# A change to a kernel

A Trainium2 kernel in raw Bass. Each change is traced through the code before it is run; then its result is given, and at the end why.

## The inputs

From the reference program:

~~~python
kernel_name = 'mk_decoder_postln_d1_seqx_r2_d1cd95'
~~~

The reference program's inputs, by name, type and shape:

~~~text
x: float32 [4, 1024, 512]
ctx_1024: float32 [4, 1024, 512]
L0_attn_wq: float32 [512, 1024]
L0_attn_wk: float32 [512, 1024]
L0_attn_wv: float32 [512, 1024]
L0_attn_wo: float32 [1024, 512]
L0_attn_rel_emb: float32 [32, 16]
L0_xattn_Wq: float32 [512, 512]
L0_xattn_bq: float32 [512]
L0_xattn_Wk: float32 [512, 512]
L0_xattn_bk: float32 [512]
L0_xattn_Wv: float32 [512, 512]
L0_xattn_bv: float32 [512]
L0_xattn_Er: float32 [1024, 32]
L0_ffn_Wg: float32 [512, 16]
L0_ffn_bg: float32 [16]
L0_ffn_w1: float32 [16, 512, 512]
L0_ffn_b1: float32 [16, 1]
L0_ffn_w2: float32 [16, 512, 512]
L0_ffn_b2: float32 [16, 1]
L0_ffn_w3: float32 [16, 512, 512]
L0_ffn_b3: float32 [16, 1]
~~~

## The kernel

This version passes the check below. Parts that the changes do not touch are left out, as marked.

~~~python
from contextlib import ExitStack
import numpy as np
import concourse.bass as bass
from concourse import mybir
F32 = mybir.dt.float32
F32R = mybir.dt.float32r
U32 = mybir.dt.uint32
ALU = mybir.AluOpType
ACT = mybir.ActivationFunctionType
AX = mybir.AxisListType
P = 128
S, D = 1024, 512
DC = D // P
ST = S // P
HALF = 512
HEADS = 16
DKV = 64
PAIRS = HEADS // 2
INNER = HEADS * DKV
IC = INNER // P
BUCKETS = 32
LINE = 2 * S
TOEP = 2 * S - P
DH = 32
QUADS = HEADS * DH // P
HPQ = P // DH
TP = 2 * ST
QG = 2 * P
GROUPS = TP // 4
XT = HPQ * ST
XV = QUADS * ST
CHUNKS = [(t, n) for t in range(ST) for n in range(0, P * (t + 1), HALF)]
NCH = len(CHUNKS)
UNITS = [(qd, t, hs) for qd in range(QUADS) for t in range(ST)
         for hs in ([(0, 1, 2, 3)] if t < ST // 2 else [(0, 1), (2, 3)])]
NU = len(UNITS)
FIRST = [sum(len(u[2]) for u in UNITS[:i]) for i in range(NU + 1)]
TURNS = [-(-len(hs) * (t + 1) // 4) for _, t, hs in UNITS]
TURN0 = [sum(TURNS[:i]) for i in range(NU + 1)]
LAST = [max(i for i, u in enumerate(UNITS) if u[:2] == (v // ST, v % ST)) for v in range(XV)]
XSCALE = float(DH) ** -0.5
E, TOPK = 16, 128
EPS = 1e-5
BIG = 3.0e38
EXTRA = 2
WXN = 3 * DC * P + EXTRA
def decoder_layer(nc, x, xT, cT, wqkv, wo, rel, onehot, wx, bv, erT, wg, bg, w1, b1, w2, b2, w3, b3,
                  row_base, ident_in, out):
    B = x.shape[0]
    ROWS = B * E
    with ExitStack() as ctx:
        def dram(name, shape):
            return nc.dram_tensor(name, shape, F32, kind="Internal").ap()
        lines_d = dram("lines_d", [HEADS, LINE])
        rows_d = dram("rows_d", [HEADS, P, LINE])
        skew_d = dram("skew_d", [XV, HPQ * P * S])
        x2_d = dram("x2_d", [B * S, D])
        y_d = dram("y_d", [B * S, D])
        logit_d = dram("logit_d", [B, E, S])
        def sem(name):
            return ctx.enter_context(nc.semaphore(name))
        psum = ctx.enter_context(nc.psum_tensor("psum", [P, 8, HALF], F32))
        SLOT = [psum[:, 0:2, :].rearrange("p a n -> p (a n)"), psum[:, 2:4, :].rearrange("p a n -> p (a n)")]
        PT = [psum[:, 4, :], psum[:, 5, :]]
        OB = [psum[:, 6, :], psum[:, 7, :]]
        TURN = [psum[:, 4, :], psum[:, 5, :], psum[:, 6, :]]
        OSUM = psum[:, 7, 0:2 * P]
        const_loaded = sem("const_loaded")
        line_made = sem("line_made")
        line_copied = sem("line_copied")
        line_stored = sem("line_stored")
        xt_loaded = sem("xt_loaded")
        xr_loaded = sem("xr_loaded")
        wo_loaded = sem("wo_loaded")
        ct_loaded = sem("ct_loaded")
        w_loaded = sem("w_loaded")
        wx_loaded = [sem(f"wx_loaded{i}") for i in range(QUADS)]
        table_loaded = [sem("table_a_loaded"), sem("table_b_loaded")]
        xt_free = sem("xt_free")
        w_free = sem("w_free")
        wx_free = sem("wx_free")
        wo_free = sem("wo_free")
        ct_free = sem("ct_free")
        table_free = [sem("table_a_free"), sem("table_b_free")]
        q_projected = sem("q_projected")
        k_projected = sem("k_projected")
        v_for_act = sem("v_for_act")
        v_for_dve = sem("v_for_dve")
        xq_projected = sem("xq_projected")
        xkv_projected = sem("xkv_projected")
# ... lines 91 to 132 left out
        def sbp(name, shape, dt=F32):
            return ctx.enter_context(nc.sbuf_tensor(name, shape, dt))
        ident = sbp("ident", [P, P])
        wg_sb = sbp("wg_sb", [P, DC, E])
        bg_sb = sbp("bg_sb", [E, 1])
        bias1 = sbp("bias1", [P, E])
        bias2 = sbp("bias2", [P, E])
        bias3 = sbp("bias3", [P, E])
        base_sb = sbp("base_sb", [B * E, 1])
        stats = sbp("stats", [P, ST, 6])
        mv = sbp("mv", [P, ST, 2])
# ... lines 144 to 148 left out
        def sb(name, shape, dt=F32):
            return attn.enter_context(nc.sbuf_tensor(name, shape, dt))
        xt = sb("xt", [P, DC, S])
        xr = sb("xr", [P, ST, D])
        wct = sb("wct", [P, DC * S])
        wo_sb = wct[:, :].rearrange("p (c n) -> p c n", c=IC)
        ct = wct[:, :].rearrange("p (c n) -> p c n", c=DC)
        w_all = sb("w_all", [P, WXN])
        w_sb = w_all[:, 0:3 * DC * P].rearrange("p (a c n) -> p a c n", a=3, c=DC)
        table = [sb("table_a", [P, TOEP]), sb("table_b", [P, TOEP])]
        wx_sb = [w_all[:, :], table[0][:, 0:WXN], table[1][:, 0:WXN], w_all[:, :]]
        wxw = [w[:, 0:3 * DC * P].rearrange("p (a c n) -> p a c n", a=3, c=DC) for w in wx_sb]
        xq = sb("xq", [P, QUADS, S])
# ... lines 162 to 182 left out
        er_sb = sb("er_sb", [P, S])
        bv_sb = sb("bv_sb", [P, D])
        lg = sc[1][0:E, :]
        HEAD = (slice(0, DKV), slice(DKV, P))
        rel_sb = sc[0][0:BUCKETS, 0:HEADS]
        onehot_sb = big[0:BUCKETS, 0:2, :].rearrange("p a n -> p (a n)").rearrange("p (c n) -> p c n", c=4)
        line_sb = big[0:HEADS, 2:4, :].rearrange("p a n -> p (a n)").rearrange("p (c n) -> p c n", c=4)
        block = attn.enter_context(nc.Block())
        def width(t):
            return P * (t + 1)
        def span(u, i):
            w = S if len(UNITS[u][2]) == 2 else HALF
            return slice(w * i, w * i + width(UNITS[u][1]))
        def probs_t(j):
            h, t = j % 2, j // 2
            return pts[:, 2 * (t // 2 % 2) + h, :, P * (t % 2):P * (t % 2) + P]
        SCORES = psum[:, 0:4, :].rearrange("p a n -> p (a n)")
        OT, OTURNED = psum[:, 7, 0:P], psum[:, 7, P:2 * P]
        CONSTS = [(ident[:, :], ident_in), (wg_sb[:, :, :], wg.rearrange("(c p) e -> p c e", p=P)),
                  (bg_sb[:, :], bg.rearrange("(e a) -> e a", a=1)),
                  (bias1[:, :], b1.rearrange("e a -> a e").to_broadcast([P, E])),
                  (bias2[:, :], b2.rearrange("e a -> a e").to_broadcast([P, E])),
                  (bias3[:, :], b3.rearrange("e a -> a e").to_broadcast([P, E])),
                  (base_sb[:, :], row_base), (bv_sb[:, :], bv.rearrange("(a d) -> a d", a=1).to_broadcast([P, D])),
                  (rel_sb, rel), (onehot_sb, onehot.rearrange("b (c n) -> b c n", c=4))] + \
                 [(er_sb[DH * i:DH * i + DH, :], erT) for i in range(HPQ)]
        NCONST = 16 * len(CONSTS)
        @block.sync
        def _(sp):
            with nc.allow_non_contiguous_dma(reason="small constants"):
                for dst, src in CONSTS:
                    sp.dma_start(dst, src).then_inc(const_loaded, 16)
            sp.wait_ge(line_copied, 1)
            sp.dma_start(lines_d, line_sb.rearrange("h c n -> h (c n)")).then_inc(line_stored, 16)
            for free in (xt_free, w_free, *table_free):
                sp.sem_inc(free, 1)
            sp.sem_inc(wo_free, 1)
            with sp.Fori(0, B) as b:
                sp.wait_ge(xt_free, 1)
                sp.sem_inc(xt_free, -1)
                sp.dma_start(xt[:, :, :], xT[bass.ds(b, 1), :, :].rearrange("a p n -> (a p) n")
                             .rearrange("p (c n) -> p c n", c=DC)).then_inc(xt_loaded, 16)
                sp.dma_start(xr[:, :, :], x[bass.ds(b, 1), :, :].rearrange("a (t p) d -> p (a t) d", p=P)
                             ).then_inc(xr_loaded, 16)
                sp.wait_ge(wo_free, 1)
                sp.sem_inc(wo_free, -1)
                sp.dma_start(wo_sb, wo.rearrange("(c p) n -> p c n", p=P)).then_inc(wo_loaded, 16)
                with sp.Fori(0, PAIRS) as hp:
                    sp.wait_ge(w_free, 1)
                    sp.sem_inc(w_free, -1)
                    sp.dma_start(w_all[:, 0:3 * DC * P],
                                 wqkv[bass.ds(hp, 1), :, :].rearrange("a p n -> (a p) n")
                                 ).then_inc(w_loaded, 16)
                    sp.wait_ge(line_stored, 16 * (HEADS + 1))
                    for i in range(2):
                        sp.wait_ge(table_free[i], 1)
                        sp.sem_inc(table_free[i], -1)
                        base = rows_d[bass.ds(2 * hp + i, 1), :, :].rearrange("a p n -> a (p n)")
                        skewed = base[:, P - 1:P - 1 + P * (LINE - 1)].rearrange("a (p n) -> (a p) n", n=LINE - 1)
                        sp.dma_start(table[i][:, :], skewed[:, 0:TOEP]).then_inc(table_loaded[i], 16)
                def load_wx(qd, free):
                    sp.wait_ge(free, 1)
                    sp.sem_inc(free, -1)
                    sp.dma_start(wx_sb[qd], wx[qd]).then_inc(wx_loaded[qd], 16)
                load_wx(0, w_free)
                load_wx(1, table_free[0])
                load_wx(2, table_free[1])
                sp.wait_ge(ct_free, 1)
                sp.sem_inc(ct_free, -1)
                sp.dma_start(ct, cT[bass.ds(b, 1), :, :].rearrange("a p n -> (a p) n")
                             .rearrange("p (c n) -> p c n", c=DC)).then_inc(ct_loaded, 16)
                def load_skewed(u):
                    qd, t, heads = UNITS[u]
                    v, w, nh = qd * ST + t, width(t), len(heads)
                    if u >= 4:
                        sp.wait_ge(max_ready, FIRST[u - 3])
                    sp.wait_ge(rel_stored[v % 3], 16 * (v // 3 + 1))
                    at = skew_d[v, P * w * heads[0] + P - 1:P * w * heads[0] + P]
                    src = bass.AP(tensor=at.tensor, offset=at.offset, ap=[[w - 1, P], [P * w, nh], [1, w]])
                    sp.dma_start(skw[u % 4].rearrange("p (h n) -> p h n", h=nh)[:, :, 0:w], src
                                 ).then_inc(skew_loaded[u % 4], 16)
                for v in range(XV):
# ... lines 265 to 274 left out
                            load_skewed(u)
                for u in range(4, NU):
                    load_skewed(u)
                sp.wait_ge(x2_ready, 1)
                sp.sem_inc(x2_ready, -1)
                for i in range(3):
                    sp.sem_inc(rel_stored[i], -16 * len(range(i, XV, 3)))
                for dst in (x2_d, y_d):
                    sp.dma_start(dst[bass.ds(b * S, S), :].rearrange("(t p) d -> p t d", p=P), xr[:, :, :]
                                 ).then_inc(x2_stored, 16)
                sp.wait_ge(logits_out, 1)
                sp.sem_inc(logits_out, -1)
                sp.dma_start(logit_d[bass.ds(b, 1), :, :].rearrange("a e n -> (a e) n"), lg
                             ).then_inc(x2_stored, 16)
                sp.wait_ge(x2_stored, 48)
                sp.sem_inc(x2_stored, -48)
        @block.gpsimd
        def _(pool):
            with pool.Fori(0, B) as b:
                with pool.Fori(0, PAIRS):
                    for k in range(TP):
                        pool.wait_ge(sums_inverted, k + 1)
                        pool.tensor_scalar(sc[k % 4][:, :], sc[k % 4][:, :], pinv[:, k % 4:k % 4 + 1], 1.0,
                                           ALU.mult, ALU.mult).then_inc(probs_scaled, 1)
                    pool.sem_inc(sums_inverted, -TP)
                def mask_future(u):
                    _, t, heads = UNITS[u]
                    pool.wait_ge(skew_loaded[u % 4], 16 * (u // 4 + 1))
                    near = skw[u % 4].rearrange("p (h n) -> p h n", h=len(heads))[:, :, P * t:P * t + P]
                    pool.affine_select(out=near, in_=near, compare_op=ALU.is_ge, fill=-BIG, base=0,
                                       pattern=[[0, len(heads)], [-1, P]], channel_multiplier=1
                                       ).then_inc(masked, 1)
                def add_output(v):
                    pool.wait_ge(ot_scaled, v + 1)
                    cols = xr[:, v % ST, P * (v // ST):P * (v // ST) + P]
                    pool.tensor_tensor(cols, o_part[:, v % 4, :], cols, ALU.add).then_inc(x_added, 1)
                for u in range(NU + 6):
                    if u < NU:
                        mask_future(u)
                    for v in range(XV):
                        if LAST[v] + 5 == u:
                            add_output(v)
                for i in range(4):
                    pool.sem_inc(skew_loaded[i], -16 * (NU // 4))
        @block.scalar
        def _(act):
            def exp_tile(k, tile, least, total, release=None):
                act.wait_ge(max_ready, k + 1)
                if release is not None:
                    act.sem_inc(release, 1)
                act.activation(tile, tile, ACT.Exp, bias=least, scale=-1.0, accum_out=total
                               ).then_inc(probs_ready, 1)
            def root_of_variance():
                act.wait_ge(var_ready, 1)
                act.sem_inc(var_ready, -1)
                act.activation(root[:, :], veps[:, :], ACT.Sqrt).then_inc(root_ready, 1)
            def even_transposes():
                for t in range(0, ST, 2):
                    act.wait_ge(pt_for_act, t // 2 + 1)
                    act.copy(xt[:, :, P * t:P * t + P], PT[0].rearrange("p (c n) -> p c n", c=DC)
                             ).then_inc(pt_by_act, 1)
                act.sem_inc(pt_for_act, -(ST // 2))
            act.wait_ge(line_made, 1)
            act.copy(line_sb, psum[0:HEADS, 0:4, :]).then_inc(line_copied, 1)
            act.wait_ge(line_stored, 16)
            for h in range(HEADS):
                act.dma_start(rows_d[h], lines_d[h:h + 1, :].to_broadcast([P, LINE])).then_inc(line_stored, 16)
            act.wait_ge(const_loaded, NCONST)
            with act.Fori(0, B):
                def copy_q():
                    act.wait_ge(q_projected, 1)
                    act.sem_inc(q_projected, -1)
                    act.copy(qf[:, :], SLOT[0]).then_inc(q_ready, 1)
                def copy_turned(t, h):
                    j = 2 * t + h
                    act.wait_ge(pt_for_act, j + 1)
                    act.copy(probs_t(j)[:, 0:4, :], TURN[2 * j % 3].rearrange("p (c n) -> p c n", c=4)).then_inc(pt_by_act, 1)
                def store_o(hp, g):
                    act.wait_ge(o_ready, g + 1)
                    act.copy(big[:, bass.ds(hp, 1), QG * g:QG * g + QG].rearrange("p a n -> p (a n)"),
                             OSUM).then_inc(o_free, 1)
                def exponentials(t):
                    for h in range(2):
                        k = 2 * t + h
                        exp_tile(k, sc[k % 4][:, :], nmax[:, k % 4:k % 4 + 1], psums[:, k % 4:k % 4 + 1],
                                 release=slot_read)
                        if t == ST - 1:
                            act.sem_inc(table_free[h], 1)
                def soften(hp, more):
                    exponentials(0)
                    act.wait_ge(v_for_act, 1)
                    act.sem_inc(v_for_act, -1)
                    act.copy(vt[:, 0:4, :], PT[0].rearrange("p (t d) -> p t d", t=4)).then_inc(v_by_act, 1)
                    exponentials(1)
                    copy_turned(0, 0)
                    copy_turned(0, 1)
                    for t in range(2, ST):
# ... lines 372 to 374 left out
                        if t >= 4 and t % 2 == 0:
                            store_o(hp, (t - 4) // 2)
                    store_o(hp, GROUPS - 2)
                    if more:
                        copy_q()
                    copy_turned(ST - 1, 0)
                    copy_turned(ST - 1, 1)
                    store_o(hp, GROUPS - 1)
                    act.sem_inc(max_ready, -TP)
                    act.sem_inc(pt_for_act, -TP)
                    act.sem_inc(o_ready, -GROUPS)
                copy_q()
                with act.Fori(0, PAIRS - 1) as pair:
                    soften(pair, True)
                soften(PAIRS - 1, False)
                root_of_variance()
                even_transposes()
                def copy_xq(qd):
                    act.wait_ge(xq_projected, qd + 1)
                    act.activation(xq[:, qd, :], SLOT[(3 * qd - 2) % 2 if qd else 0], ACT.Identity,
                                   bias=wx_sb[qd][:, WXN - 2:WXN - 1]).then_inc(xq_ready, 1)
                def copy_rel(qd, j):
                    t, n = CHUNKS[j]
                    v, m = qd * ST + t, min(HALF, width(t) - n)
                    act.wait_ge(rel_for_act, NCH * qd + j + 1)
                    if v >= 3:
                        act.wait_ge(rel_stored[v % 3], 16 * (v // 3))
                    act.copy(relb[v % 3][:, 0:2, n:n + m], psum[:, 4:6, 0:m]).then_inc(rel_by_act, 1)
                copy_xq(0)
                for qd in range(QUADS):
# ... lines 405 to 410 left out
                def copy_xturned(u, g):
                    _, t, heads = UNITS[u]
                    m, v = TURN0[u] + g, UNITS[u][0] * ST + t
                    n = P * min(4, len(heads) * (t + 1) - 4 * g)
                    at = P * (heads[0] * (t + 1) + 4 * g)
                    act.wait_ge(pt_for_act, m // 2 + 1)
                    act.copy(ptx[v % 2][:, at:at + n], TURN[m % 3][:, 0:n]).then_inc(pt_by_act, 1)
                def copy_ot(v):
                    act.wait_ge(ot_ready, v + 1)
                    act.copy(ot_sb[:, v % 2, :], OT).then_inc(ot_copied, 1)
                def xexp(u, i):
                    k = FIRST[u] + i
                    exp_tile(k, scx[u % 2][:, span(u, i)], xmax[:, k:k + 1], xsum[:, k:k + 1])
                for i in range(2):
                    act.wait_ge(rel_stored[i], 16 * len(range(i, XV, 3)))
                for u in range(NU + 4):
                    for v in range(XV):
                        if LAST[v] + 3 == u:
                            copy_ot(v)
                    for part in range(2):
# ... lines 431 to 435 left out
                        if u < NU:
                            nh = len(UNITS[u][2]) // 2
                            for i in range(nh * part, nh * part + nh):
                                xexp(u, i)
# ... lines 440 to 445 left out
        def _(dve):
            def done(ins):
                ins.then_inc(dve_self, 1)
                dve.wait_ge(dve_self, 1)
                dve.sem_inc(dve_self, -1)
            def normalize_rows():
                for t in range(ST):
                    ins = dve.bn_aggr(mv[:, t, :], stats[:, t, :])
                done(ins)
                dve.tensor_scalar(veps[:, :], mv[:, :, 1], EPS, None, ALU.add).then_inc(var_ready, 1)
                dve.wait_ge(root_ready, 1)
                dve.sem_inc(root_ready, -1)
                done(dve.reciprocal(inv[:, :], root[:, :]))
                done(dve.tensor_tensor(inv[:, :], inv[:, :], veps[:, :], ALU.mult))
                done(dve.tensor_tensor(root[:, :], root[:, :], inv[:, :], ALU.add))
                done(dve.tensor_scalar(root[:, :], root[:, :], 0.5, None, ALU.mult))
                done(dve.reciprocal(rstd[:, :], root[:, :]))
                for t in range(ST):
                    dve.tensor_scalar(xr[:, t, :], xr[:, t, :], mv[:, t, 0:1], rstd[:, t:t + 1],
                                      ALU.subtract, ALU.mult).then_inc(norm_ready, 1)
            def odd_transposes():
                for t in range(1, ST, 2):
                    dve.wait_ge(pt_for_dve, t // 2 + 1)
                    dve.tensor_copy(xt[:, :, P * t:P * t + P], PT[1].rearrange("p (c n) -> p c n", c=DC)
                                    ).then_inc(pt_by_dve, 1)
                dve.sem_inc(pt_for_dve, -(ST // 2))
            dve.wait_ge(const_loaded, NCONST)
            with dve.Fori(0, B):
                def copy_k():
                    dve.wait_ge(k_projected, 1)
                    dve.sem_inc(k_projected, -1)
                    dve.tensor_copy(kf[:, :], SLOT[1]).then_inc(k_ready, 1)
                def add_bias(t, h):
                    k = 2 * t + h
                    if t == 0:
                        dve.wait_ge(table_loaded[h], 16)
                        dve.sem_inc(table_loaded[h], -16)
                    dve.wait_ge(scores_ready, k + 1)
                    off = P * (ST - 1 - t)
                    dve.tensor_tensor_reduce(sc[k % 4][:, :], SLOT[h], table[h][:, off:off + S], -1.0,
                                             BIG, ALU.add, ALU.min, nmax[:, k % 4:k % 4 + 1]
                                             ).then_inc(max_ready, 1)
                def invert_sum(t, h):
                    k = 2 * t + h
                    dve.wait_ge(probs_ready, k + 1)
                    dve.reciprocal(pinv[:, k % 4:k % 4 + 1], psums[:, k % 4:k % 4 + 1]
                                   ).then_inc(sums_inverted, 1)
                def copy_turned(t, h):
                    j = 2 * t + h
                    dve.wait_ge(pt_for_dve, j + 1)
                    dve.tensor_copy(probs_t(j)[:, 4:8, :], TURN[(2 * j + 1) % 3].rearrange("p (c n) -> p c n", c=4)
                                    ).then_inc(pt_by_dve, 1)
# ... lines 498 to 525 left out
                copy_k()
                with dve.Fori(0, PAIRS - 1):
                    add_biases(True)
                add_biases(False)
                dve.wait_ge(xr_loaded, 16)
                dve.sem_inc(xr_loaded, -16)
                for t in range(ST):
                    dve.wait_ge(y_ready, t + 1)
                    done(dve.tensor_tensor(xr[:, t, :], SLOT[t % 2][:, 0:D], xr[:, t, :], ALU.add))
                    dve.sem_inc(y_added, 1)
                    ins = dve.bn_stats(stats[:, t, :], xr[:, t, :])
                done(ins)
                dve.sem_inc(y_ready, -ST)
                normalize_rows()
                odd_transposes()
                def copy_xk(qd, i):
                    r = 3 * qd + (2 if qd + 1 < QUADS else 1)
                    dve.wait_ge(xkv_projected, i)
                    dve.tensor_scalar(xk[:, qd, :], SLOT[r % 2], wx_sb[qd][:, WXN - 1:WXN], None, ALU.add
                                      ).then_inc(xkv_ready, 1)
                def copy_xv(qd, i):
                    r = 3 * qd + (3 if qd + 1 < QUADS else 2)
                    dve.wait_ge(xkv_projected, i)
                    bias = bv_sb[:, P * qd:P * qd + P].rearrange("p (a n) -> p a n", a=1).to_broadcast([P, ST, P])
                    dve.tensor_tensor(xv[:, qd, :, :], SLOT[r % 2].rearrange("p (t n) -> p t n", t=ST), bias, ALU.add
                                      ).then_inc(xkv_ready, 1)
                def copy_rel(qd, j):
                    t, n = CHUNKS[j]
                    v, m = qd * ST + t, min(HALF, width(t) - n)
                    dve.wait_ge(rel_for_dve, NCH * qd + j + 1)
                    if v >= 3:
                        dve.wait_ge(rel_stored[v % 3], 16 * (v // 3))
                    dve.tensor_copy(relb[v % 3][:, 2:4, n:n + m], psum[:, 6:8, 0:m]).then_inc(rel_by_dve, 1)
                for qd in range(QUADS):
                    k_at = 7 if qd + 1 < QUADS else 3
# ... lines 561 to 568 left out
                def add_relative(u, i):
                    k = FIRST[u] + i
                    at = span(u, i)
                    dve.wait_ge(scores_ready, k + 1)
                    dve.wait_ge(masked, u + 1)
                    dve.tensor_tensor_reduce(scx[u % 2][:, at], SCORES[:, at], skw[u % 4][:, at], -XSCALE, BIG,
                                             ALU.add, ALU.min, xmax[:, k:k + 1]).then_inc(max_ready, 1)
                def copy_xturned(u, g):
                    _, t, heads = UNITS[u]
                    m, v = TURN0[u] + g, UNITS[u][0] * ST + t
                    n = P * min(4, len(heads) * (t + 1) - 4 * g)
                    at = P * (heads[0] * (t + 1) + 4 * g)
                    dve.wait_ge(pt_for_dve, m // 2 + 1)
                    dve.tensor_copy(ptx[v % 2][:, at:at + n], TURN[m % 3][:, 0:n]).then_inc(pt_by_dve, 1)
                def invert_xsums(v):
                    dve.wait_ge(probs_ready, FIRST[LAST[v] + 1])
                    dve.reciprocal(xinv[:, HPQ * v:HPQ * v + HPQ], xsum[:, HPQ * v:HPQ * v + HPQ]
                                   ).then_inc(xsums_inverted, 1)
                def scale_output(v):
                    dve.wait_ge(ot_turned, v + 1)
                    dve.wait_ge(xsums_inverted, v + 1)
                    if v >= 4:
                        dve.wait_ge(x_added, v - 3)
                    scale = xinv[:, HPQ * v:HPQ * v + HPQ].rearrange("p (h a) -> p h a", a=1).to_broadcast([P, HPQ, DH])
                    dve.tensor_tensor(o_part[:, v % 4, :].rearrange("p (h d) -> p h d", h=HPQ),
                                      OTURNED.rearrange("p (h d) -> p h d", h=HPQ), scale, ALU.mult
                                      ).then_inc(ot_scaled, 1)
                for i in (2, 0, 1):
                    dve.wait_ge(rel_stored[i], 16 * len(range(i, XV, 3)))
                for u in range(NU + 4):
                    for part in range(2):
                        if u < NU:
                            nh = len(UNITS[u][2]) // 2
                            for i in range(nh * part, nh * part + nh):
                                add_relative(u, i)
# ... lines 604 to 621 left out
                for t in range(ST):
                    ins = dve.bn_stats(stats[:, t, :], xr[:, t, :])
                done(ins)
                normalize_rows()
# ... lines 626 to 633 left out
                done(ins)
                dve.sem_inc(logits_copied, 1)
                dve.sem_inc(logits_out, 1)
        @block.tensor
        def _(pe):
            def transpose_rows():
                for t in range(ST):
                    pe.wait_ge(norm_ready, t + 1)
                    if t >= 2:
                        pe.wait_ge(pt_by_dve if t % 2 else pt_by_act, t // 2)
                    for c in range(DC):
                        mm = pe.transpose(PT[t % 2][:, P * c:P * c + P], xr[:, t, P * c:P * c + P], ident[:, :])
                    mm.then_inc(pt_for_dve if t % 2 else pt_for_act, 1)
                pe.wait_ge(pt_by_act, ST // 2)
                pe.wait_ge(pt_by_dve, ST // 2)
                pe.sem_inc(pt_by_act, -(ST // 2))
                pe.sem_inc(pt_by_dve, -(ST // 2))
                pe.sem_inc(norm_ready, -ST)
            pe.wait_ge(const_loaded, NCONST)
            for c in range(4):
                mm = pe.matmul(psum[0:HEADS, c, :], rel_sb, onehot_sb[:, c, :], start=True, stop=True)
            mm.then_inc(line_made, 1)
            pe.sem_inc(o_free, 2)
            with pe.Fori(0, B):
                pe.wait_ge(xt_loaded, 16)
                pe.sem_inc(xt_loaded, -16)
                def project_qk(a):
                    if a == 0:
                        pe.wait_ge(w_loaded, 16)
                        pe.sem_inc(w_loaded, -16)
                    for n in range(2):
                        for c in range(DC):
                            mm = pe.matmul(psum[:, 2 * a + n, :], w_sb[:, a, c, :],
                                           xt[:, c, HALF * n:HALF * n + HALF], start=(c == 0), stop=(c == DC - 1))
                    mm.then_inc((q_projected, k_projected)[a], 1)
                def project_v(n):
                    for t in range(4):
                        tok = P * (4 * n + t)
                        for c in range(DC):
                            mm = pe.matmul(PT[n][:, P * t:P * t + P], xt[:, c, tok:tok + P],
                                           w_sb[:, 2, c, :], start=(c == 0), stop=(c == DC - 1))
                    mm.then_inc((v_for_act, v_for_dve)[n], 1)
                def score(t):
# ... lines 677 to 683 left out
                    for n in range(2):
                        for h in range(2):
                            mm = pe.matmul(psum[:, 2 * h + n, :], qf[HEAD[h], P * t:P * t + P],
                                           kf[HEAD[h], HALF * n:HALF * n + HALF], start=True, stop=True)
                            if n == 1:
                                mm.then_inc(scores_ready, 1)
                def turn(t, h):
                    j = 2 * t + h
                    pe.wait_ge(probs_scaled, j + 1)
                    for half in range(2):
# ... lines 694 to 702 left out
                        for c in range(4):
                            col = P * (4 * half + c)
                            mm = pe.transpose(TURN[(2 * j + half) % 3][:, P * c:P * c + P], sc[j % 4][:, col:col + P], ident[:, :])
                        mm.then_inc((pt_for_act, pt_for_dve)[half], 1)
                def weigh(g, half):
                    pe.wait_ge((pt_by_act, pt_by_dve)[half], 4 * g + 4)
                    if half == 0:
                        pe.wait_ge(o_free, g + 2)
                    for c in range(4 * half, 4 * half + 4):
                        for h in range(2):
                            mm = pe.matmul(OSUM[HEAD[h], :], vt[:, c, HEAD[h]],
                                           pts[:, 2 * (g % 2) + h, c, :], start=(c == 0), stop=(c == ST - 1))
                    if half == 1:
                        mm.then_inc(o_ready, 1)
# ... lines 717 to 745 left out
                project_qk(1)
                with pe.Fori(0, PAIRS - 1):
                    attend(True)
                attend(False)
                pe.wait_ge(o_free, 2)
                pe.wait_ge(wo_loaded, 16)
                pe.sem_inc(wo_loaded, -16)
                for t in range(ST):
                    if t >= 2:
                        pe.wait_ge(y_added, t - 1)
                    for c in range(IC):
                        mm = pe.matmul(SLOT[t % 2][:, 0:D], big[:, c, P * t:P * t + P], wo_sb[:, c, :],
                                       start=(c == 0), stop=(c == IC - 1))
                    mm.then_inc(y_ready, 1)
                pe.wait_ge(y_added, ST)
                pe.sem_inc(y_added, -ST)
                pe.sem_inc(ct_free, 1)
                transpose_rows()
                pe.wait_ge(ct_loaded, 16)
                pe.sem_inc(ct_loaded, -16)
                def project_part(r, a, qd, part):
                    if part == 0:
                        if r >= 2:
                            pe.wait_ge(*evacuated(r - 2))
                        if a == 0:
                            pe.wait_ge(wx_loaded[qd], 16)
                            pe.sem_inc(wx_loaded[qd], -16)
                        if r == 5:
                            pe.sem_inc(wx_free, 1)
                    if a < 2:
                        n = part // 2
                        for c in range(2 * (part % 2), 2 * (part % 2) + 2):
                            mm = pe.matmul(psum[:, 2 * (r % 2) + n, :], wxw[qd][:, a, c, :],
                                           (xt, ct)[a][:, c, HALF * n:HALF * n + HALF], start=(c == 0),
                                           stop=(c == DC - 1))
                    else:
                        for t in range(2 * part, 2 * part + 2):
                            for c in range(DC):
                                mm = pe.matmul(SLOT[r % 2][:, P * t:P * t + P], ct[:, c, P * t:P * t + P],
                                               wxw[qd][:, 2, c, :], start=(c == 0), stop=(c == DC - 1))
                    if part == 3:
                        mm.then_inc((xq_projected, xkv_projected, xkv_projected)[a], 1)
                def evacuated(r):
                    if r == 0:
                        return xq_ready, 1
                    i, step = (r - 1) // 3, (r - 1) % 3
                    if i == QUADS - 1:
                        return xkv_ready, 2 * i + step + 1
                    return (xq_ready, i + 2) if step == 0 else (xkv_ready, 2 * i + step)
                def relative(qd, j):
# ... lines 796 to 802 left out
                    for h in range(HPQ):
                        mm = pe.matmul(psum[:, 4 + h, 0:m], xq[DH * h:DH * h + DH, qd, P * t:P * t + P],
                                       er_sb[DH * h:DH * h + DH, S - w + n:S - w + n + m], start=True, stop=True)
                        if h == 1:
                            mm.then_inc(rel_for_act, 1)
# ... lines 808 to 823 left out
                def xscore(u):
# ... lines 825 to 828 left out
                    for n in range(0, w, HALF):
                        m = min(HALF, w - n)
                        for i, h in enumerate(heads):
                            at = span(u, i).start + n
                            mm = pe.matmul(SCORES[:, at:at + m], xq[DH * h:DH * h + DH, qd, P * t:P * t + P],
                                           xk[DH * h:DH * h + DH, qd, n:n + m], start=True, stop=True)
                            if n + m == w:
                                mm.then_inc(scores_ready, 1)
                def xturn(u, g):
                    _, t, heads = UNITS[u]
                    m = TURN0[u] + g
                    if m >= 3:
                        pe.wait_ge((pt_by_dve, pt_by_act)[m % 2], (m - 3) // 2 + 1)
                    for i in range(4 * g, min(4 * g + 4, len(heads) * (t + 1))):
                        if i % (t + 1) == 0 or i == 4 * g:
                            pe.wait_ge(probs_ready, FIRST[u] + i // (t + 1) + 1)
                        at = span(u, i // (t + 1)).start + P * (i % (t + 1))
                        mm = pe.transpose(TURN[m % 3][:, P * (i % 4):P * (i % 4) + P], scx[u % 2][:, at:at + P],
                                          ident[:, :])
                    mm.then_inc((pt_for_act, pt_for_dve)[m % 2], 1)
                def xweigh(v):
                    qd, t = v // ST, v % ST
                    if v >= 1:
                        pe.wait_ge(ot_scaled, v)
                    pe.wait_ge(pt_by_act, (TURN0[LAST[v] + 1] + 1) // 2)
                    pe.wait_ge(pt_by_dve, TURN0[LAST[v] + 1] // 2)
                    for c in range(t + 1):
                        for h in range(HPQ):
                            at = P * (h * (t + 1) + c)
                            mm = pe.matmul(OT[DH * h:DH * h + DH, :], xv[:, qd, c, DH * h:DH * h + DH],
                                           ptx[v % 2][:, at:at + P], start=(c == 0), stop=(c == t))
                    mm.then_inc(ot_ready, 1)
                def turn_back(v):
                    pe.wait_ge(ot_copied, v + 1)
                    pe.transpose(OTURNED, ot_sb[:, v % 2, :], ident[:, :]).then_inc(ot_turned, 1)
                for u in range(NU + 4):
                    if u < NU:
# ... lines 866 to 879 left out
                transpose_rows()
                for free in (w_free, *table_free, wo_free):
                    pe.sem_inc(free, 1)
                pe.sem_inc(probs_ready, -FIRST[NU])
# ... lines 884 to 887 left out
                for n in range(2):
                    for c in range(DC):
                        mm = pe.matmul(OB[n][0:E, :], wg_sb[:, c, :], xt[:, c, HALF * n:HALF * n + HALF],
                                       start=(c == 0), stop=(c == DC - 1))
                mm.then_inc(logits_ready, 1)
# ... lines 893 to 897 left out
        def sf(name, shape, dt=F32):
            return ffn.enter_context(nc.sbuf_tensor(name, shape, dt))
# ... lines 900 to 922 left out
        BANK = [psum[:, i, :] for i in range(8)]
# ... lines 924 to 946 left out
        def store_rows(sp, b):
            sp.wait_ge(fin_ready, b + 1)
            sp.dma_start(out[b].rearrange("(t p) d -> p t d", p=P), fin[b % 2][:, :, :]
                         ).then_inc(fin_stored[b % 2], 16)
        @block2.sync
        def _(sp):
            sp.dma_start(pr[:, :], logit_d.rearrange("b e n -> (b e) n")).then_inc(lg_loaded, 16)
            for n in range(2):
                sp.sem_inc(we_free[n], 1)
            with sp.Fori(0, E) as e:
                for n, w in enumerate((w1, w2, w3)):
                    sp.wait_ge(we_free[n], 1)
                    sp.sem_inc(we_free[n], -1)
                    sp.dma_start(w_e[n][:, :, :], w[bass.ds(e, 1), :, :].rearrange("a (c p) n -> p (a c) n", p=P)
                                 ).then_inc(we_loaded[n], 16)
            sp.wait_ge(experts_done, 1)
            for b in range(B):
                if b >= 2:
                    sp.wait_ge(fin_stored[b % 2], 16 * (b // 2))
                sp.dma_start(fin[b % 2][:, :, :], y_d[b * S:b * S + S, :].rearrange("(t p) d -> p t d", p=P)
                             ).then_inc(fin_loaded[b % 2], 16)
                if b >= 1:
                    store_rows(sp, b - 1)
            store_rows(sp, B - 1)
            for i in range(min(2, B)):
                sp.wait_ge(fin_stored[i], 16 * ((B + 1 - i) // 2))
        @block2.gpsimd
        def _(pool):
            def gather(e):
                pool.tensor_copy(idx_g[:, :], rows[:, :, bass.ds(e, 1)].rearrange("p b a -> p (b a)")
                                 ).then_inc(idx_copied, 1)
                pool.wait_ge(idx_copied, 1)
                pool.sem_inc(idx_copied, -1)
                for b in range(B):
                    pool.indirect_dma_start(tok[:, b, :], None, x2_d,
                                            bass.IndirectOffsetOnAxis(ap=idx_g[:, b:b + 1], axis=0)
                                            ).then_inc(gathered[b], 16)
            pool.wait_ge(picks_done, 1)
            gather(0)
            pool.sem_inc(oute_free, 1)
            with pool.Fori(0, E) as e:
                pool.wait_ge(tok_free, 1)
                pool.sem_inc(tok_free, -1)
                pool.tensor_copy(idx_s[:, :], idx_g[:, :]).then_inc(idx_copied, 1)
                pool.wait_ge(idx_copied, 1)
                pool.sem_inc(idx_copied, -1)
                gather(e + 1)
                pool.wait_ge(oute_ready, 1)
                pool.sem_inc(oute_ready, -1)
                for b in range(B):
                    pool.indirect_dma_start(y_d, bass.IndirectOffsetOnAxis(ap=idx_s[:, b:b + 1], axis=0),
                                            oute[:, b, :], None, compute_op=ALU.add).then_inc(scattered[b], 16)
                for b in range(B):
                    pool.wait_ge(scattered[b], 16 * (e + 1))
                pool.sem_inc(oute_free, 1)
            for b in range(B):
                pool.wait_ge(gathered[b], 16 * (E + 1))
            pool.sem_inc(experts_done, 1)
        @block2.scalar
        def _(act):
            act.wait_ge(row_max_ready, 1)
            act.activation(pr[:, :], pr[:, :], ACT.Exp, bias=rmax[:, :], accum_out=rsum[:, :]
                           ).then_inc(row_exp_ready, 1)
            for b in range(B):
                act.wait_ge(fin_var, b + 1)
                act.activation(froot[:, b % 2, :], fve[:, b % 2, :], ACT.Sqrt).then_inc(fin_root, 1)
        @block2.vector
        def _(dve):
            def done(ins):
                ins.then_inc(dve_self, 1)
                dve.wait_ge(dve_self, 1)
                dve.sem_inc(dve_self, -1)
# ... lines 1019 to 1032 left out
            dve.memset(rows[:, :, E:E + 1], 0)
            dve.tensor_scalar(row_no[:, :], top_at[:, :], base_sb[:, 0:1], None, ALU.add).then_inc(picked, 1)
            dve.wait_ge(picks_turned, 1)
            dve.tensor_copy(rows[:, :, 0:E], BANK[0][:, 0:ROWS].rearrange("p (b e) -> p b e", b=B))
# ... lines 1037 to 1039 left out
            NT = B * P
            with dve.Fori(0, E) as e:
                for c in range(DC):
                    dve.wait_ge(bank_full, c + 1)
                    dve.tensor_copy(tokT[:, c, :], BANK[c][:, 0:NT]).then_inc(bank_empty, 1)
                for layer in range(2):
                    for c in range(DC):
                        dve.wait_ge(bank_full, DC * (layer + 1) + c + 1)
                        src = BANK[4 * (1 - layer) + c][:, 0:NT]
                        dve.tensor_scalar(hid[layer][:, c, :], src, (bias1, bias2)[layer][:, bass.ds(e, 1)], 0.0,
                                          ALU.add, ALU.max).then_inc(bank_empty, 1)
                dve.wait_ge(oute_free, 1)
                dve.sem_inc(oute_free, -1)
                for b in range(B):
                    dve.wait_ge(bank_full, 3 * DC + b + 1)
                    dve.tensor_scalar(oute[:, b, :], BANK[4 + b], bias3[:, bass.ds(e, 1)],
                                      vals[:, b, bass.ds(e, 1)], ALU.add, ALU.mult).then_inc(bank_empty, 1)
                dve.sem_inc(bank_full, -(3 * DC + B))
                done(dve.drain())
# ... lines 1059 to 1082 left out
        def _(pe):
            pe.wait_ge(picked, 1)
            pe.transpose(BANK[0][:, 0:ROWS], row_no[:, :], ident[0:ROWS, 0:ROWS])
            pe.transpose(BANK[1][:, 0:ROWS], top[:, :], ident[0:ROWS, 0:ROWS]).then_inc(picks_turned, 1)
            NT = B * P
            with pe.Fori(0, E) as e:
                for b in range(B):
                    pe.wait_ge(gathered[b], 16 * (e + 1))
                for c in range(DC):
                    pe.wait_ge(bank_empty, c + 1)
                    for b in range(B):
                        mm = pe.transpose(BANK[c][:, P * b:P * b + P], tok[:, b, P * c:P * c + P], ident[:, :])
                    mm.then_inc(bank_full, 1)
                for layer in range(2):
                    src = (tokT, hid[0])[layer]
                    for o in range(DC):
                        pe.wait_ge(bank_empty, DC * (layer + 1) + o + 1)
                        if o == 0:
                            pe.wait_ge(bank_empty, 8 + DC * (layer + 1))
                            pe.wait_ge(we_loaded[layer], 16)
                            pe.sem_inc(we_loaded[layer], -16)
                            pe.sem_inc((tok_free, we_free[0])[layer], 1)
                        for c in range(DC):
                            mm = pe.matmul(BANK[4 * (1 - layer) + o][:, 0:NT], w_e[layer][:, c, P * o:P * o + P],
                                           src[:, c, :], start=(c == 0), stop=(c == DC - 1))
                        mm.then_inc(bank_full, 1)
                    if layer == 0:
                        pe.sem_inc(we_free[2], 1)
                pe.wait_ge(bank_empty, 8 + 3 * DC)
                pe.sem_inc(we_free[1], 1)
                pe.wait_ge(we_loaded[2], 16)
                pe.sem_inc(we_loaded[2], -16)
                for b in range(B):
                    for c in range(DC):
                        mm = pe.matmul(BANK[4 + b], hid[1][:, c, P * b:P * b + P], w_e[2][:, c, :],
                                       start=(c == 0), stop=(c == DC - 1))
                    mm.then_inc(bank_full, 1)
                pe.sem_inc(bank_empty, -(3 * DC + B))
        ffn.close()
_BUCKETS, _FAR = 32, 128
def _bucket_of_distance():
    rel = np.arange(-(S - 1), S + 1)
    n, half = np.abs(rel), _BUCKETS // 2
    exact = half // 2
    far = exact + (np.log(np.maximum(n, 1).astype(np.float32) / np.float32(exact))
                   / np.float32(np.log(_FAR / exact)) * np.float32(half - exact)).astype(np.int32)
    bucket = (rel > 0) * half + np.where(n < exact, n, np.minimum(far, half - 1))
    return (np.arange(_BUCKETS)[:, None] == bucket[None, :]).astype(np.float32)
def kernel(**inputs):
# ... lines 1132 to 1135 left out
    def columns(t):
        return t.reshape(nb, S, DC, P).transpose(0, 3, 2, 1).reshape(nb, P, DC * S)
    def chunks(w, groups):
        return w.reshape(DC, P, groups, P).transpose(2, 1, 0, 3)
    wqkv = np.stack([chunks(a[f"attn_w{n}"], PAIRS) for n in "qkv"], 2).reshape(PAIRS, P, 3 * DC * P)
# ... lines 1141 to 1145 left out
        rel=a["attn_rel_emb"], onehot=_bucket_of_distance(), wx=wx, bv=a["xattn_bv"], erT=a["xattn_Er"].T,
        wg=a["ffn_Wg"], bg=a["ffn_bg"], w1=a["ffn_w1"], b1=a["ffn_b1"], w2=a["ffn_w2"], b2=a["ffn_b2"],
        w3=a["ffn_w3"], b3=a["ffn_b3"],
        row_base=np.repeat(np.arange(nb) * S, E).astype(np.float32)[:, None], ident_in=np.eye(P, dtype=np.float32))
    nc = bacc.Bacc("TRN2", target_bir_lowering=False, num_devices=1)
    feeds, aps = {}, {}
    for name, v in arrays.items():
        v = np.ascontiguousarray(v)
        feeds[f"{name}_dram"] = v
        aps[name] = nc.dram_tensor(f"{name}_dram", v.shape, mybir.dt.from_np(v.dtype), kind="ExternalInput").ap()
    out = nc.dram_tensor("out_dram", (nb, S, D), F32, kind="ExternalOutput").ap()
# ... lines 1157 to 1160 left out
~~~

## The check

Each version is built for the chip and then run in the instruction-level simulator with its race detector on. The run must end, and the outputs must be finite and agree with the reference within bounds. A version can fail by a data race, a semaphore race, a deadlock, NaN or inf, wrong values, a read of memory that it has not written, or a refusal by the build. The simulator fills memory that was never written with NaN and refuses most reads of bytes that still belong to an earlier tile.

## Change 1, to the kernel above

~~~diff
--- before.py
+++ after.py
@@ -69,6 +69,8 @@
         line_made = sem("line_made")
         line_copied = sem("line_copied")
         line_stored = sem("line_stored")
+        first_loaded = sem("first_loaded")
+        rows_stored = [sem("rows_stored_first"), sem("rows_stored_rest")]
         xt_loaded = sem("xt_loaded")
         xr_loaded = sem("xr_loaded")
         wo_loaded = sem("wo_loaded")
@@ -198,22 +200,19 @@
             return pts[:, 2 * (t // 2 % 2) + h, :, P * (t % 2):P * (t % 2) + P]
         SCORES = psum[:, 0:4, :].rearrange("p a n -> p (a n)")
         OT, OTURNED = psum[:, 7, 0:P], psum[:, 7, P:2 * P]
-        CONSTS = [(ident[:, :], ident_in), (wg_sb[:, :, :], wg.rearrange("(c p) e -> p c e", p=P)),
+        FIRST_CONSTS = [(rel_sb, rel), (onehot_sb, onehot.rearrange("b (c n) -> b c n", c=4)), (ident[:, :], ident_in)]
+        CONSTS = [(wg_sb[:, :, :], wg.rearrange("(c p) e -> p c e", p=P)),
                   (bg_sb[:, :], bg.rearrange("(e a) -> e a", a=1)),
                   (bias1[:, :], b1.rearrange("e a -> a e").to_broadcast([P, E])),
                   (bias2[:, :], b2.rearrange("e a -> a e").to_broadcast([P, E])),
                   (bias3[:, :], b3.rearrange("e a -> a e").to_broadcast([P, E])),
-                  (base_sb[:, :], row_base), (bv_sb[:, :], bv.rearrange("(a d) -> a d", a=1).to_broadcast([P, D])),
-                  (rel_sb, rel), (onehot_sb, onehot.rearrange("b (c n) -> b c n", c=4))] + \
+                  (base_sb[:, :], row_base), (bv_sb[:, :], bv.rearrange("(a d) -> a d", a=1).to_broadcast([P, D]))] + \
                  [(er_sb[DH * i:DH * i + DH, :], erT) for i in range(HPQ)]
         NCONST = 16 * len(CONSTS)
         @block.sync
         def _(sp):
-            with nc.allow_non_contiguous_dma(reason="small constants"):
-                for dst, src in CONSTS:
-                    sp.dma_start(dst, src).then_inc(const_loaded, 16)
-            sp.wait_ge(line_copied, 1)
-            sp.dma_start(lines_d, line_sb.rearrange("h c n -> h (c n)")).then_inc(line_stored, 16)
+            for dst, src in FIRST_CONSTS:
+                sp.dma_start(dst, src).then_inc(first_loaded, 16)
             for free in (xt_free, w_free, *table_free):
                 sp.sem_inc(free, 1)
             sp.sem_inc(wo_free, 1)
@@ -222,24 +221,26 @@
                 sp.sem_inc(xt_free, -1)
                 sp.dma_start(xt[:, :, :], xT[bass.ds(b, 1), :, :].rearrange("a p n -> (a p) n")
                              .rearrange("p (c n) -> p c n", c=DC)).then_inc(xt_loaded, 16)
-                sp.dma_start(xr[:, :, :], x[bass.ds(b, 1), :, :].rearrange("a (t p) d -> p (a t) d", p=P)
-                             ).then_inc(xr_loaded, 16)
-                sp.wait_ge(wo_free, 1)
-                sp.sem_inc(wo_free, -1)
-                sp.dma_start(wo_sb, wo.rearrange("(c p) n -> p c n", p=P)).then_inc(wo_loaded, 16)
-                with sp.Fori(0, PAIRS) as hp:
+                for hp in range(PAIRS):
                     sp.wait_ge(w_free, 1)
                     sp.sem_inc(w_free, -1)
-                    sp.dma_start(w_all[:, 0:3 * DC * P],
-                                 wqkv[bass.ds(hp, 1), :, :].rearrange("a p n -> (a p) n")
-                                 ).then_inc(w_loaded, 16)
-                    sp.wait_ge(line_stored, 16 * (HEADS + 1))
+                    sp.dma_start(w_all[:, 0:3 * DC * P], wqkv[hp]).then_inc(w_loaded, 16)
+                    if hp == 0:
+                        sp.wait_ge(rows_stored[0], 16 * 2)
+                    if hp == 1:
+                        sp.wait_ge(rows_stored[1], 16 * (HEADS - 2))
                     for i in range(2):
                         sp.wait_ge(table_free[i], 1)
                         sp.sem_inc(table_free[i], -1)
-                        base = rows_d[bass.ds(2 * hp + i, 1), :, :].rearrange("a p n -> a (p n)")
-                        skewed = base[:, P - 1:P - 1 + P * (LINE - 1)].rearrange("a (p n) -> (a p) n", n=LINE - 1)
+                        base = rows_d[2 * hp + i].rearrange("p n -> (p n)")
+                        skewed = base[P - 1:P - 1 + P * (LINE - 1)].rearrange("(p n) -> p n", n=LINE - 1)
                         sp.dma_start(table[i][:, :], skewed[:, 0:TOEP]).then_inc(table_loaded[i], 16)
+                    if hp == 0:
+                        sp.dma_start(xr[:, :, :], x[bass.ds(b, 1), :, :].rearrange("a (t p) d -> p (a t) d", p=P)
+                                     ).then_inc(xr_loaded, 16)
+                        sp.wait_ge(wo_free, 1)
+                        sp.sem_inc(wo_free, -1)
+                        sp.dma_start(wo_sb, wo.rearrange("(c p) n -> p c n", p=P)).then_inc(wo_loaded, 16)
                 def load_wx(qd, free):
                     sp.wait_ge(free, 1)
                     sp.sem_inc(free, -1)
@@ -290,6 +291,9 @@
                 sp.sem_inc(x2_stored, -48)
         @block.gpsimd
         def _(pool):
+            with nc.allow_non_contiguous_dma(reason="small constants"):
+                for dst, src in CONSTS:
+                    pool.dma_start(dst, src).then_inc(const_loaded, 16)
             with pool.Fori(0, B) as b:
                 with pool.Fori(0, PAIRS):
                     for k in range(TP):
@@ -335,11 +339,13 @@
                              ).then_inc(pt_by_act, 1)
                 act.sem_inc(pt_for_act, -(ST // 2))
             act.wait_ge(line_made, 1)
-            act.copy(line_sb, psum[0:HEADS, 0:4, :]).then_inc(line_copied, 1)
+            act.copy(line_sb, psum[0:HEADS, 4:8, :]).then_inc(line_copied, 1)
+            act.wait_ge(line_copied, 1)
+            act.dma_start(lines_d, line_sb.rearrange("h c n -> h (c n)")).then_inc(line_stored, 16)
             act.wait_ge(line_stored, 16)
             for h in range(HEADS):
-                act.dma_start(rows_d[h], lines_d[h:h + 1, :].to_broadcast([P, LINE])).then_inc(line_stored, 16)
-            act.wait_ge(const_loaded, NCONST)
+                act.dma_start(rows_d[h], lines_d[h:h + 1, :].to_broadcast([P, LINE])
+                              ).then_inc(rows_stored[h >= 2], 16)
             with act.Fori(0, B):
                 def copy_q():
                     act.wait_ge(q_projected, 1)
@@ -469,7 +475,6 @@
                     dve.tensor_copy(xt[:, :, P * t:P * t + P], PT[1].rearrange("p (c n) -> p c n", c=DC)
                                     ).then_inc(pt_by_dve, 1)
                 dve.sem_inc(pt_for_dve, -(ST // 2))
-            dve.wait_ge(const_loaded, NCONST)
             with dve.Fori(0, B):
                 def copy_k():
                     dve.wait_ge(k_projected, 1)
@@ -649,9 +654,9 @@
                 pe.sem_inc(pt_by_act, -(ST // 2))
                 pe.sem_inc(pt_by_dve, -(ST // 2))
                 pe.sem_inc(norm_ready, -ST)
-            pe.wait_ge(const_loaded, NCONST)
+            pe.wait_ge(first_loaded, 16 * len(FIRST_CONSTS))
             for c in range(4):
-                mm = pe.matmul(psum[0:HEADS, c, :], rel_sb, onehot_sb[:, c, :], start=True, stop=True)
+                mm = pe.matmul(psum[0:HEADS, 4 + c, :], rel_sb, onehot_sb[:, c, :], start=True, stop=True)
             mm.then_inc(line_made, 1)
             pe.sem_inc(o_free, 2)
             with pe.Fori(0, B):
@@ -761,6 +766,7 @@
                 pe.sem_inc(y_added, -ST)
                 pe.sem_inc(ct_free, 1)
                 transpose_rows()
+                pe.wait_ge(const_loaded, NCONST)
                 pe.wait_ge(ct_loaded, 16)
                 pe.sem_inc(ct_loaded, -16)
                 def project_part(r, a, qd, part):
~~~

### Trace

1. Hunks in order.
- Semaphores `first_loaded` and `rows_stored[0..1]` are added.
- The constant list splits. `rel_sb` (in `sc[0]`), `onehot_sb` (in `big`) and `ident` go to `FIRST_CONSTS` on sync; the other constants keep `const_loaded`.
- Sync loses `wait_ge(line_copied, 1)` and the `lines_d` store.
- The pair loop on sync becomes a Python `range`, with waits on `rows_stored`. The `xr` and `wo` loads move behind the first pair's table loads.
- Pool issues the remaining constants.
- Scalar copies the line from banks 4 to 7, waits, stores `lines_d`, and issues row stores on `rows_stored[h >= 2]`. It drops its `NCONST` wait.
- Vector drops its `NCONST` wait.
- Tensor waits on `first_loaded`, writes banks 4 to 7, and waits for `NCONST` only after the first `transpose_rows()` of a batch.

2. First loads. Three DMAs add 16 each to `first_loaded`, and the wait is `16 * len(FIRST_CONSTS)` = 48, the full total. A smaller count could be made from parts of several DMAs, since the DMA page of the Trainium skill says only the full count means landed data. Here the total is awaited, so `rel_sb`, `onehot_sb` and `ident` are all present before the first matmul. Their last dimensions are contiguous on both sides, so leaving `allow_non_contiguous_dma` costs nothing.

3. Line path. The four matmuls write `psum[0:HEADS, 4 + c, :]` for c = 0..3, banks 4, 5, 6, 7, each with 512 fp32, one bank apiece. `line_made` rides on the last one and matmuls complete in order. Scalar reads `psum[0:HEADS, 4:8, :]`, the same banks and shape. The copy increments `line_copied`, scalar waits for 1, then issues the DMA that reads `line_sb`. Is the own-engine producer ordered with the DMA? Yes, by `act.wait_ge(line_copied, 1)`. Then `line_stored` reaches 16 before any row DMA reads `lines_d`.

4. Row stores. h = 0, 1 give `rows_stored[0]` 32; h = 2..15 give `rows_stored[1]` 14 * 16 = 224. Sync at hp = 0 waits for `16 * 2` = 32 and reads rows 0 and 1. At hp = 1 it waits for `16 * (HEADS - 2)` = 224 and reads rows 2 and 3. For hp = 2..7 the rows 4..15 are already covered by that wait. Nothing decrements either semaphore, so in the second batch the waits pass at once on data long landed. No partial count is used.

5. Address shapes. `wqkv[hp]` is [128, 1536] and the destination is `w_all[:, 0:1536]`. `rows_d[2 * hp + i]` is [128, 2048], flattened to 262144. The slice runs from 127 to 127 + 128 * 2047 = 262143, inside the row set. Split with n = 2047 and cut to 1920, it matches `table[i]`, which has TOEP = 1920 columns. The last head is 2 * 7 + 1 = 15. The skew is the one previously formed.

6. The removed `sp.wait_ge(line_copied, 1)` used to delay `xt_free`, and so the `xt` load, and so `project_qk`, until scalar had drained the line from PSUM. Can a projection now overwrite or collide with the line? `project_qk(a)` writes `psum[:, 2 * a + n, :]`, banks 0 to 3, while scalar reads banks 4 to 7. Those are different banks, and the PSUM page of the Trainium skill places collisions within one bank and quadrant, so this overlap is clean.

7. The next writers of banks 4 to 7 are `project_v` (banks 4 and 5), `turn` (4 to 6) and `weigh` (7). `turn` waits on `probs_scaled`, which follows Pool, Vector and Scalar work for the tile. Scalar reaches `exp_tile` only after the line copy and `copy_q`, so `turn` and `weigh` are behind the read. For `project_v`, a `q_ready` wait before it would order it: `q_ready` comes from `copy_q`, and scalar has by then passed `line_copied`. The body of `attend` and the wait lines of `score` are left out. `soften` takes V after `exponentials(0)`, which fits scores being issued first, but the printed lines do not fix the order. This stays the one open residue; no printed line shows a fault.

8. SBUF aliases. `rel_sb` sits in `sc[0]`, whose first later writer is `add_bias(0, 0)` behind `scores_ready`, signalled by tensor after the line matmuls. `onehot_sb` uses `big[0:32, 0:2]`, first overwritten by `store_o`, behind `o_ready`, also from tensor. `line_sb` uses `big[0:16, 2:4]`; scalar itself writes `big` later and has waited for `line_stored` 16, so the DMA's read is finished. `xt`, `w_all` and the tables share no printed name with these.

9. Late constants. Who reads them first? `er_sb` is read in `relative`, on tensor after `pe.wait_ge(const_loaded, NCONST)`. `bv_sb` is read by vector in `copy_xv`, behind `xkv_projected`, whose producer matmul follows the same wait. The gate weights `wg_sb` are read by tensor later still. `bg_sb` belongs to the logits, whose consumer code is partly omitted; the logit matmuls come after the wait. `bias1..3` and `base_sb` are used in the second block. The earlier `transpose_rows()` needs `ident` only, already covered by `first_loaded`. Attention on vector uses tables, scores and `xr`, none of them constants. With seven entries plus four `er_sb` loads, NCONST is 176, the complete total of the Pool DMAs.

10. Pool issue. These are fp32 to fp32 DMAs to SBUF, legal on the Pool queue, and the non-contiguous permission encloses them. Nothing on Pool waits for them, so `sums_inverted` work follows freely. They read inputs and write buffers nobody else writes.

11. Moved loads. After hp = 0's tables, sync issues `xr`, waits for `wo_free` and loads `wo`. At the first trip `wo_free` is 1 from the start. In later batches tensor raises `w_free`, both table frees and `wo_free` together, before any new attention. Could the table wait ahead of `xr` block it? `table_free` is 1 at hp = 0, and the row stores depend on scalar, which depends only on `line_made`. Vector needs `xr` after the pair loops, so lateness does not stop it. The old `xr` contents in a later batch were drained by `wait_ge(x2_stored, 48)`.

12. Cycle search at start: sync loads first constants, tensor makes the line, scalar stores the rows, sync loads tables, vector adds bias. Sync issues `xt` and `w_all` before waiting on rows, so tensor's projections proceed and nothing in the chain points back. For hp = 1, `w_free` comes from tensor within the first pair, whose data are already issued; the 224 wait follows the `w_sb` load and relies on scalar DMAs issued before `copy_q`.

13. Weighing. Every moved wait has a full-count replacement or a transitive path. The riskiest new access is the line in banks 4 to 7 against the first V projection. The printed part that closes most of it is projections in banks 0 to 3 plus scalar's `act.wait_ge(line_copied, 1)` before `copy_q`; the rest is in omitted lines. The forecast is that the version passes, with a PSUM race as the leading alternative.

Verdict before the run: it passes the check (chance of passing: 86 in 100).

### Result

The version passed the check. It also gave the right result on a Trainium2 chip.

## Why change 1 passed

A near version failed with a data race:

~~~text
PsumBankConflict: PSUM bank conflict (core 0): PE WRITE(psum) and the earlier Activation READ(psum) both use PSUM bank 0, partitions 0-31, and nothing orders them: the earlier instruction is Activation instruction #1 and engine PE is only synchronized with Activation instructions through #0.
Prior Instruction I-748 : ACT TensorCopy wait:S[line_made]>=1 out=[dt.float32@big_set+2048:[[8192, 16], [1, 2048]]] in=[dt.float32@psum_set:[[4096, 16], [1, 2048]]]  update:S[line_copied]++1
[cut]
~~~

From that version to this one:

~~~diff
--- before.py
+++ after.py
@@ -340,5 +340,5 @@
                 act.sem_inc(pt_for_act, -(ST // 2))
             act.wait_ge(line_made, 1)
-            act.copy(line_sb, psum[0:HEADS, 0:4, :]).then_inc(line_copied, 1)
+            act.copy(line_sb, psum[0:HEADS, 4:8, :]).then_inc(line_copied, 1)
             act.wait_ge(line_copied, 1)
             act.dma_start(lines_d, line_sb.rearrange("h c n -> h (c n)")).then_inc(line_stored, 16)
@@ -657,5 +657,5 @@
             pe.wait_ge(first_loaded, 16 * len(FIRST_CONSTS))
             for c in range(4):
-                mm = pe.matmul(psum[0:HEADS, c, :], rel_sb, onehot_sb[:, c, :], start=True, stop=True)
+                mm = pe.matmul(psum[0:HEADS, 4 + c, :], rel_sb, onehot_sb[:, c, :], start=True, stop=True)
             mm.then_inc(line_made, 1)
             pe.sem_inc(o_free, 2)
~~~

The place where this could most easily have broken is bank 0. The old code held the first `xt` load behind `sp.wait_ge(line_copied, 1)`, and the first projection waits for `xt_loaded`, so scalar's line copy was finished before tensor reused banks 0 to 3. The change removes that wait and leaves no printed wait from the copy to `project_qk(0)`.

What keeps it right is the move of the line: tensor writes `psum[0:HEADS, 4 + c, :]` and scalar reads `psum[0:HEADS, 4:8, :]`, banks 4 to 7, while `psum[:, 2 * a + n, :]` with `a` 0 or 1 stays in banks 0 to 3.

The near version kept `0:4`. Its message names a PE write against `I-748`, the ACT copy of the line, in bank 0, partitions 0-31, with PE synchronized only through Activation instruction #0 while the copy is #1. The message prints no PE instruction; the first Q projection is the likely one. The deciding rule is in the message and in the PSUM page of the Trainium skill: two engines in one bank and quadrant must be ordered.

Later writers of banks 4 to 7 come behind it. `turn` waits on `probs_scaled`, which needs scalar exponentials after the copy. The wait ahead of the first V projection is in left-out lines.

The trace in hindsight. The forecast was right. Step 6 decided it: it saw that the removed wait had held back the projection, and that banks 0 to 3 and banks 4 to 7 keep the two apart. The recounts hold: 48, 32, 224, 262143 and 176.

Step 7 left the order of the first V projection open, since `attend` and part of `score` are not printed. Step 12 took the source of `w_free` within the first pair from unprinted lines too. The simulator pass settles both for the checker: no race on banks 4 and 5, and no deadlock at the second pair. The chip run gave the right result, which alone does not prove that order.

To carry over. When a start-up wait is removed so that loads begin earlier, follow what it ordered through the load to the first PSUM writer, and check that this writer's banks differ from those another engine may still be reading, or that another wait orders them.
